# A change to a kernel

A Trainium2 kernel in raw Bass. Each change is traced through the code before it is run; then its result is given, and at the end why.

## The inputs

From the reference program:

~~~python
kernel_name = 'mk_gnn_ffn_d2_gnn_r8_2bf898'
~~~

The reference program's inputs, by name, type and shape:

~~~text
x: float32 [6250, 256]
src: int32 [106250]
dst: int32 [106250]
edge_attr_3: float32 [106250, 3]
L0_gnn_W: float32 [256, 256]
L0_gnn_a_src: float32 [8, 32]
L0_gnn_a_dst: float32 [8, 32]
L0_gnn_edge_W: float32 [256, 3]
L0_gnn_edge_b: float32 [256]
L0_gnn_bias: float32 [256]
L0_ffn_W_fx: float32 [256, 512]
L0_ffn_b_fx: float32 [512]
L0_ffn_W_x: float32 [256, 512]
L0_ffn_b_x: float32 [512]
L0_ffn_W_slice: float32 [64, 64]
L0_ffn_b_slice: float32 [64]
L0_ffn_W_q: float32 [64, 64]
L0_ffn_W_k: float32 [64, 64]
L0_ffn_W_v: float32 [64, 64]
L0_ffn_W_out: float32 [512, 256]
L0_ffn_b_out: float32 [256]
L0_ffn_temperature: float32 [1, 8, 1, 1]
L1_gnn_W_u: float32 [8, 256]
L1_gnn_b_u: float32 [8]
L1_gnn_W_v: float32 [8, 256]
L1_ffn_Wr: float32 [256, 8]
L1_ffn_br: float32 [8]
L1_ffn_ln_g: float32 [8, 256]
L1_ffn_ln_b: float32 [8, 256]
L1_ffn_W1: float32 [8, 256, 1024]
L1_ffn_b1: float32 [8, 1024]
L1_ffn_W2: float32 [8, 1024, 256]
L1_ffn_b2: float32 [8, 256]
~~~

## The kernel

This version passes the check below. Parts that the changes do not touch are left out, as marked.

~~~python
import numpy as np
import concourse.bass as bass
from concourse import mybir
from contextlib import ExitStack
F32 = mybir.dt.float32
BF16 = mybir.dt.bfloat16
I32 = mybir.dt.int32
ALU = mybir.AluOpType
ACT = mybir.ActivationFunctionType
AX = mybir.AxisListType.X
N = 6250
E = 106250
D = 256
H = 8
HD = D // H
P = 125
NT = N // P
# ... lines 18 to 20 left out
NPAD = QT * Q
# ... lines 22 to 26 left out
NB = 64
RW = D + 2 * H
RX = RW + D
MW = D + H
CMAX = (E // C + 3 * QT + 6 * WIN) // 4 * 4
WMAX = (E // (WIN * C) + 2 * QT + 8) // 4 * 4
# ... lines 33 to 36 left out
X = 8
# ... lines 38 to 42 left out
class Chain:
    def __init__(self, eng, sem, base=0):
        self.eng, self.sem, self.base, self.n = eng, sem, base, 0
    def link(self, ins, wait=True):
        ins.then_inc(self.sem, 1)
# ... lines 48 to 50 left out
    def wait(self, n=None):
        self.eng.wait_ge(self.sem, self.base + (self.n if n is None else n))
# ... lines 53 to 58 left out
def take(eng, sem):
    eng.wait_ge(sem, 1)
    eng.sem_inc(sem, -1)
# ... lines 62 to 66 left out
def peeled(eng, n, body):
    body(0, True)
    with eng.Fori(1, n) as u:
        body(u, False)
class Mem:
# ... lines 72 to 82 left out
    def sem(self, name):
        self.sems.append(self.nc.alloc_semaphore(name))
        return self.sems[-1]
class Norm:
    def __init__(self, m, name, p=P, nt=NT, unroll=5):
# ... lines 88 to 90 left out
    def tile(self, v, t, x):
        return v.bn_stats(self.st[:, bass.ds(t, 1), :].rearrange("p a c -> p (a c)"), x.rearrange("p a c -> p (a c)"))
    def statistics(self, eng, v, x):
        n = self.unroll
        with eng.Fori(0, self.nt // n) as u:
            for r in range(n):
                self.tile(v, n * u + r, x[:, bass.ds(n * u + r, 1), :])
    def variance(self, v, ch, done, ts=slice(None)):
# ... lines 99 to 107 left out
    def scales(self, v, ch, done, ts=slice(None)):
# ... lines 109 to 111 left out
def sort_nodes(nc, K, ins, dr):
    with ExitStack() as stack:
        m = Mem(nc, stack)
        J, R, RB, W, GT, PG, B = 2, 10, 5, 10, 10, 5, 2
        EJ = EP // J
        OHW = NT * NB
        PF = P // 16 * 16
        x = m.sb("p_x", [P, NT, D])
        row = m.sb("p_row", [P, RB, RW])
# ... lines 121 to 129 left out
        hot = wide[:, 0:OHW].rearrange("p (t b) -> p t b", b=NB)
        tot = wide[:, OHW:2 * OHW].rearrange("p (b t) -> p b t", b=NB)
        below = m.sb("p_below", [P, J, N], BF16)
        ones = m.sb("p_ones", [P, 1], BF16)
        node = m.sb("p_node", [P, NT])
        blk_i = m.sb("p_blk_i", [P, NT], I32)
        blk = m.sb("p_blk", [P, NT])
        cnt = m.sb("p_cnt", [P, NT])
        drow = m.sb("p_drow", [P, R, EJ], I32)
        rpf = m.sb("p_rpf", [P, NT])
        following = m.sb("p_following", [P, 1])
        zrow = m.sb("p_zrow", [NPAD - N, RX])
        wn = m.sb("p_wn", [128, 2, D])
        aa = m.sb("p_aa", [128, 2, 2])
        amask = m.sb("p_amask", [128, 4])
        ablk = m.sb("p_ablk", [128, 2, 2 * H])
        xn = m.sb("o_xn", [P, 2, D])
        xnT = m.sb("o_xnT", [128, 2, 2, P])
        deg = m.sb("o_deg", [P, NT])
        bkt = m.sb("o_bkt", [P, NT])
        exc = m.sb("o_exc", [P, NB, NT])
        rank = m.sb("o_rank", [P, NT, NB])
        posf = m.sb("o_posf", [P, NT])
        pos = m.sb("o_pos", [P, NT], I32)
        iota_q = m.sb("o_iota_q", [P, Q])
        tq = m.sb("o_tq", [P, NT])
        pq = m.sb("o_pq", [P, NT])
        at_q = m.sb("o_at_q", [P, B, PG, Q])
        at_t = m.sb("o_at_t", [P, B, PG, QT])
        vals = m.sb("o_vals", [P, B, PG, 3, QT])
        whole = m.sb("o_whole", [Q, 3, QT], I32)
        padc = m.sb("o_padc", [Q, 1])
        dmax = m.sb("o_dmax", [QT, 1])
        ci = m.sb("o_ci", [QT, 1], I32)
        cf = m.sb("o_cf", [QT, 1])
        c8 = m.sb("o_c8", [QT, 1])
        wf = m.sb("o_wf", [QT, 1])
        none = m.sb("o_none", [QT, 1])
        lastp = m.sb("o_lastp", [QT, 1])
        diag = m.sb("o_diag", [QT, QT])
        tail = m.sb("o_tail", [1, 4], I32)
        spare = m.sb("o_spare", [1, QT])
        deep = m.sb("o_deep", [1, QT])
        aim = m.sb("o_aim", [1, QT])
        reach = m.sb("o_reach", [1, QT])
        shallow = m.sb("o_shallow", [QT, 1])
        notlast = m.sb("o_notlast", [QT, 1])
        pT = [m.ps(f"o_pT{r}", [128, 2, 256]) for r in range(2)]
        pH = [m.ps(f"o_pH{r}", [P, 512]) for r in range(2)]
        pR = m.ps("o_pR", [Q, 512])
        pTt = m.ps("o_pTt", [P, 512])
        pM = m.ps("o_pM", [128, 512])
        pW = pM[:, 64:128].rearrange("p (k c) -> p k c", k=2)
        pD = pM[:, 128:256]
        pC = pM[0:1, 256:448].rearrange("p (a c) -> p a c", a=3)
        banks = (pH[0][:], pH[1][:], pTt[:], pR[0:P, :], pT[0][0:P, 0, :])
# ... lines 186 to 192 stand in the diff
        ablk_ok = m.sem("p_ablk_ok"); wa_ok = m.sem("p_wa_ok"); wx_ok = m.sem("p_wx_ok")
        rp_ok = m.sem("p_rp_ok"); next_in = m.sem("p_next_in"); pace = m.sem("p_pace")
        hot_ok = m.sem("o_hot_ok"); mm_ok = m.sem("o_mm_ok"); taken = m.sem("o_taken"); hot2 = m.sem("o_hot2"); placed = m.sem("o_placed")
        deg_ok = m.sem("o_deg_ok"); dT_ok = m.sem("o_dT_ok"); cnt_ok = m.sem("o_cnt_ok"); pre_ok = m.sem("o_pre_ok")
        xn_ok = m.sem("o_xn_ok"); t_ok = m.sem("o_t_ok"); xnT_ok = m.sem("o_xnT_ok"); h_ok = m.sem("o_h_ok")
# ... lines 198 to 204 stand in the diff
            @block.sync
            def _(sp):
                sp.dma_start(dst0[:], ins["dst"].rearrange("(p j e) -> p j e", p=P, j=J)[:, :, 0], allow_slow_non_contiguous=True).then_inc(d_in, 16)
                for l in lanes:
                    sp.dma_start(x[l, :, :], ins["x"].rearrange("(p t) c -> p t c", t=NT)[l, :, :]).then_inc(x_in, 16)
                for l in lanes:
                    sp.dma_start(srcw[l, :], ins["src"].rearrange("(p e) -> p e", p=P)[l, :]).then_inc(e_in, 16)
                    sp.dma_start(attrw[l, :, :].rearrange("p e c -> p (e c)"), ins["edge_attr_3"].rearrange("(p e) c -> p (e c)", p=P)[l, :]).then_inc(e_in, 16)
                sp.wait_ge(rec_made, 2)
                for l in lanes:
                    sp.dma_start(dr["rec"][0:E, :].rearrange("(p e) c -> p (e c)", p=P)[l, :].bitcast(F32), rec[l, :, :].rearrange("p e c -> p (e c)")).then_inc(rec_out, 16)
                sp.wait_ge(consts, 2)
                sp.dma_start(dr["rec"][E:E + WIN * C, :].rearrange("(o e) c -> o (e c)", o=1).bitcast(F32), zrow[0:1, 0:4 * WIN * C]).then_inc(rec_out, 16)
                sp.dma_start(dr["rows0"][N:NPAD, :], zrow[:, 0:RW]).then_inc(misc_out, 16)
                sp.dma_start(dr["own0"][N:NPAD, :], zrow[:]).then_inc(misc_out, 16)
                sp.dma_start(dr["rows1"][N:NPAD, 0:MW], zrow[:, MW:2 * MW]).then_inc(misc_out, 16)
                sp.dma_start(dr["rows1"][N:NPAD, MW:RW], zrow[:, D:MW]).then_inc(misc_out, 16)
                def kept(u):
                    for r in range(W):
                        sp.wait_ge(row_ok, W * u + (r + 1))
# ... lines 225 to 242 stand in the diff
                wide_iota(iota_n, N, 0, 0).then_inc(numbered, 1)
                pool.memset(ones[:], 1.0)
                wide_iota(node[:], NT, 0, NT)
                wide_iota(K["iota64"][:], NB, 0, 0)
                wide_iota(iota_q[:], Q, 0, 0)
                pool.iota(spare[:], pattern=[[3, QT]], base=CMAX, channel_multiplier=0, allow_small_or_imprecise_dtypes=True)
                pool.iota(padc[:], pattern=[[0, 1]], base=N - QL, channel_multiplier=1, allow_small_or_imprecise_dtypes=True)
                pool.memset(following[:], float(E))
                pool.memset(lastp[:], 1.0)
                pool.memset(K["ident"][:], 0.0)
                pool.memset(K["tri"][:], 1.0)
                pool.memset(K["ones"][:], 1.0)
                pool.memset(amask[:], 1.0)
                pool.memset(zrow[:], 0.0).then_inc(consts, 1)
                pool.wait_ge(consts, 1)
                pool.affine_select(out=K["ident"][:], in_=K["ident"][:], compare_op=ALU.not_equal, fill=1.0, base=0,
                                   pattern=[[-1, 128]], channel_multiplier=1)
                pool.affine_select(out=K["tri"][:], in_=K["tri"][:], compare_op=ALU.is_gt, fill=0.0, base=0,
                                   pattern=[[1, 128]], channel_multiplier=-1)
                pool.affine_select(out=padc[:], in_=padc[:], compare_op=ALU.is_ge, fill=0.0, base=-QL, pattern=[[0, 1]],
                                   channel_multiplier=1)
                pool.affine_select(out=lastp[:], in_=lastp[:], compare_op=ALU.is_ge, fill=0.0, base=1 - QT, pattern=[[0, 1]],
                                   channel_multiplier=1)
                pool.memset(zrow[:, D:D + H], -BIG)
                pool.affine_select(out=amask[:], in_=amask[:], compare_op=ALU.is_ge, fill=0.0, base=0,
                                   pattern=[[-HD, 4]], channel_multiplier=1).then_inc(consts, 1)
                pool.wait_ge(consts, 2)
                pool.affine_select(out=amask[:], in_=amask[:], compare_op=ALU.is_ge, fill=0.0, base=HD - 1,
                                   pattern=[[HD, 4]], channel_multiplier=-1).then_inc(consts, 1)
                dview = ins["dst"].rearrange("(b e) -> b e", e=EJ)
                for t in range(NT):
                    if t % GT == 0:
                        pool.wait_ge(idx_ok, t // GT + 1)
                    if t >= R:
                        pool.wait_ge(used, t - R + 1)
                    pool.indirect_dma_start(out=drow[:, t % R, :], out_offset=None, in_=dview,
                                            in_offset=bass.IndirectOffsetOnAxis(ap=blk_i[:, t:t + 1], axis=0)
                                            ).then_inc(landed[t % R], 16)
                pool.wait_ge(rp_ok, 1)
                pool.dma_start(following[0:P - 1, :], rpf[1:P, 0:1], allow_slow_non_contiguous=True).then_inc(next_in, 16)
            @block.vector
            def _(dve):
                v = nc.vector
                ch = Chain(dve, vch)
                def index(g):
                    ts = slice(g * GT, (g + 1) * GT)
                    dve.wait_ge(counted, (g + 1) * GT)
                    v.tensor_scalar(blk_i[:, ts], pN[g], -1.0, 0.0, ALU.add, ALU.max).then_inc(idx_ok, 1)
                    v.tensor_scalar(blk[:, ts], pN[g], -1.0, 0.0, ALU.add, ALU.max)
                def count(t):
                    dve.wait_ge(landed[t % R], 16 * (t // R) + 16)
                    return v.tensor_scalar(drow[:, t % R, :], drow[:, t % R, :], node[:, t:t + 1], 0.0, ALU.is_lt, ALU.add, accum_out=cnt[:, t:t + 1]).then_inc(used, 1)
                dve.wait_ge(d_in, 16)
                ch.link(v.tensor_copy(dst0f[:], dst0[:]))
                dve.wait_ge(numbered, 1)
# ... lines 298 to 303 stand in the diff
                for k in range(2):
                    for s in range(2):
                        last = v.tensor_scalar(ablk[:, k, s * H + 4 * k:s * H + 4 * k + 4], amask[:], aa[:, k, s:s + 1], None, ALU.mult)
                last.then_inc(ablk_ok, 1)
                dve.wait_ge(x_in, 32)
# ... lines 309 to 317 stand in the diff
                ch.link(v.memset(norm.a[:], 0.0))
                norm.variance(v, ch, stats)
                dve.wait_ge(e_in, 64)
                v.tensor_copy(rec[:, :, 0].bitcast(I32), srcw[:]).then_inc(rec_made, 1)
# ... lines 322 to 328 stand in the diff
                v.scalar_tensor_tensor(rpf[:], blk[:], float(EJ), cnt[:], ALU.mult, ALU.add).then_inc(rp_ok, 1)
                dve.wait_ge(rp_ok, 1)
                v.tensor_tensor(deg[:, 0:NT - 1], rpf[:, 1:NT], rpf[:, 0:NT - 1], ALU.subtract)
                dve.wait_ge(next_in, 16)
                ch.link(v.tensor_tensor(deg[:, NT - 1:NT], following[:], rpf[:, NT - 1:NT], ALU.subtract))
                ch.link(v.tensor_scalar(bkt[:], deg[:], float(NB - 1), None, ALU.min))
# ... lines 335 to 344 stand in the diff
                ch.link(v.tensor_tensor(exc[:].rearrange(flat), exc[:].rearrange(flat), tots, ALU.subtract))
                ch.link(v.tensor_tensor(rank[:], rank[:], exc[:].rearrange("p b t -> p t b"), ALU.add))
                ch.link(v.tensor_tensor(rank[:], rank[:], hot, ALU.mult))
                ch.link(v.reduce_sum(posf[:], rank[:], axis=AX))
                ch.link(v.tensor_copy(pos[:], posf[:]))
                ch.link(v.tensor_scalar(pos[:], pos[:], 7, None, ALU.arith_shift_right))
                ch.link(v.tensor_copy(tq[:], pos[:]))
                ch.link(v.scalar_tensor_tensor(pq[:], tq[:], -float(Q), posf[:], ALU.mult, ALU.add))
                for g in range(NT // PG):
                    b, ts = g % B, slice(g * PG, (g + 1) * PG)
                    if g >= B:
                        dve.wait_ge(placed, g - B + 1)
                    v.tensor_tensor(at_q[:, b, :, :], over(iota_q[:], 1, PG), over(pq[:, ts], 2, Q), ALU.is_equal)
                    ch.link(v.tensor_tensor(at_t[:, b, :, :], over(iota_q[:, 0:QT], 1, PG), over(tq[:, ts], 2, QT), ALU.is_equal))
                    for k, val in enumerate((node, rpf, deg)):
                        last = v.tensor_tensor(vals[:, b, :, k, :], at_t[:, b, :, :], over(val[:, ts], 2, QT), ALU.mult)
                    last.then_inc(hot2, 1)
                dve.wait_ge(placed, NT // PG)
                ch.link(v.tensor_scalar(whole[:].rearrange("q k t -> q (k t)"), pR[:, 0:3 * QT], 0.25, None, ALU.add))
                v.tensor_copy(K["deg"][:], whole[:, 2, :]).then_inc(deg_ok, 1)
                v.tensor_copy(K["pt"][:, 0:QT - 1, 0], whole[:, 0, 0:QT - 1])
                v.tensor_scalar(K["pt"][:, QT - 1, 0:1], whole[:, 0, QT - 1:QT], padc[:], None, ALU.add)
                v.tensor_copy(K["rp"][:], whole[:, 1, :])
                dve.wait_ge(dT_ok, 1)
                ch.link(v.reduce_max(dmax[:], pD[0:QT, :], axis=AX))
                ch.link(v.tensor_scalar(ci[:], dmax[:], float(C - 1), None, ALU.add))
                ch.link(v.tensor_scalar(ci[:], ci[:], CLOG, None, ALU.arith_shift_right))
                v.tensor_scalar(notlast[:], lastp[:], -1.0, 1.0, ALU.mult, ALU.add)
                ch.link(v.tensor_scalar(cf[:], ci[:], 3.0, None, ALU.max))
                v.tensor_scalar(c8[:], cf[:], float(WIN), None, ALU.min)
                ch.link(v.tensor_scalar(ci[:], cf[:], -1.0, None, ALU.add))
                ch.link(v.tensor_scalar(ci[:], ci[:], WLOG, None, ALU.arith_shift_right))
                ch.link(v.tensor_tensor(wf[:], ci[:], lastp[:], ALU.max))
                v.tensor_scalar(none[:], wf[:], 0.0, None, ALU.is_equal)
                v.scalar_tensor_tensor(shallow[:], cf[:], float(WIN - 1), notlast[:], ALU.is_lt, ALU.mult)
                v.tensor_scalar(dmax[:], cf[:], float(WIN), float(WIN), ALU.max, ALU.subtract)
                ch.link(v.memset(diag[:], 0.0))
                ch.link(v.tensor_scalar(diag[:], K["ident"][0:QT, 0:QT], dmax[:], float(C), ALU.mult, ALU.mult))
                dve.sem_inc(cnt_ok, 1)
                dve.wait_ge(pre_ok, 1)
                v.tensor_copy(K["cap"][:], pD[:, 0:QT])
                v.tensor_copy(K["ct"][:, 0:QT], pC[:, 0, 0:QT])
                v.tensor_copy(K["wt"][:, 0:QT + 3], pC[:, 1, 0:QT + 3])
                v.tensor_copy(K["end"][:], pC[:, 0, QT:QT + 1])
                ch.link(v.tensor_scalar(reach[:], pC[:, 2, 0:QT], -3.0, None, ALU.add))
                v.scalar_tensor_tensor(K["pl"][:], pC[:, 0, 0:QT], 8.0, reach[:], ALU.mult, ALU.add)
# ... lines 391 to 400 left out
            def _(act):
# ... lines 402 to 412 left out
                def normed(u, r):
                    tc = bass.ds(W * u + r, 1)
# ... lines 415 to 419 left out
                def rows(u, r, early):
# ... lines 421 to 424 left out
                    s.activation(row[:, r % RB, :], pH[r % 2][:, 0:RW], ACT.Copy).then_inc(row_ok, 1)
                def group(u, first, last_group):
                    for r in range(W):
                        if r < W - 1 or not last_group:
                            normed(u, r + 1)
                        turned(u, r)
                        if r > 0:
                            rows(u, r - 1, first and r - 1 < RB)
                    rows(u, W - 1, False)
                normed(0, 0)
                paired(act, NT // W, group)
            @block.tensor
            def _(pe):
                t_ = nc.tensor
                bl = below[:].rearrange("p j (n t) -> p j t n", t=NT)
                pe.wait_ge(consts, 1)
                pe.wait_ge(below_ok, J)
                for t in range(NT):
                    for j in range(J):
                        last = t_.matmul(pN[t // GT][:, t % GT:t % GT + 1], bl[:, j, t, :], ones[:], start=(j == 0), stop=(j == J - 1))
                    last.then_inc(counted, 1)
                pe.wait_ge(ablk_ok, 1)
                for i in range(2):
                    for k in range(2):
                        last = t_.matmul(pW[:, i, 0:2 * H], wn[:, k, i * 128:(i + 1) * 128], ablk[:, k, :], start=(k == 0), stop=(k == 1))
                last.then_inc(wa_ok, 1)
                def turn(t, b):
                    pe.wait_ge(xn_ok, t + 1)
                    for k in range(2):
                        last = t_.transpose(pT[b][:, k, 0:P], xn[:, b, k * 128:(k + 1) * 128], K["ident"][0:P, 0:P])
                    last.then_inc(t_ok, 1)
                def product(t, b, early):
                    pe.wait_ge(xnT_ok, t + 1)
                    if not early:
                        pe.sem_inc(pace, 1)
                        pe.wait_ge(row_ok, t - 1)
                    for k in range(2):
                        last = t_.matmul(pH[b][:, 0:D + 2 * H], xnT[:, b, k, :], wx[:, k, :], start=(k == 0), stop=(k == 1))
                    last.then_inc(h_ok, 1)
                def group(u, first, last_group):
                    for r in range(W):
                        if r < W - 1 or not last_group:
                            turn(W * u + (r + 1), (r + 1) % 2)
                        product(W * u + r, r % 2, first and r < 2)
                def ranks():
                    pe.wait_ge(hot_ok, 1)
                    for j, (a, b) in enumerate(cols):
# ... lines 472 to 479 stand in the diff
                    for i in range(PG):
                        last = t_.matmul(pR[:, 0:3 * QT], at_q[:, g % B, i, :], vals[:, g % B, i, :, :].rearrange("p k t -> p (k t)"),
                                         start=(g == 0 and i == 0), stop=(g == NT // PG - 1 and i == PG - 1))
                    last.then_inc(placed, 1)
                pe.wait_ge(wx_ok, 1)
# ... lines 485 to 492 stand in the diff
                    place(g)
                pe.wait_ge(deg_ok, 1)
                t_.transpose(pD[0:QT, :], K["deg"][:], K["ident"][:]).then_inc(dT_ok, 1)
                pe.wait_ge(cnt_ok, 1)
                t_.matmul(pC[:, 0, 0:QT + 1], cf[:], K["tri"][0:QT, 0:QT + 1], start=True, stop=True)
                t_.matmul(pC[:, 1, 0:QT + 1], wf[:], K["tri"][0:QT, 0:QT + 1], start=True, stop=True)
                t_.matmul(pC[:, 1, QT + 1:QT + 2], none[:], K["ones"][0:QT, 0:1], start=True, stop=True)
                t_.matmul(pC[:, 1, QT + 2:QT + 3], shallow[:], K["ones"][0:QT, 0:1], start=True, stop=True)
                t_.matmul(pC[:, 2, 0:QT], c8[:], K["ident"][0:QT, 0:QT], start=True, stop=True)
                t_.matmul(pD[:, 0:QT], K["ones"][0:QT, :], diag[:], start=True, stop=True).then_inc(pre_ok, 1)
def groups(eng, K):
    return eng.value_load(K["ct"][0:1, QT + 1:QT + 2], min_val=1, max_val=CMAX // 4 - 4)
FIRST = 33
def own_rows(pool, K, dr, dall, t, own_in):
    pool.indirect_dma_start(out=dall[:, t, :], out_offset=None, in_=dr["own0"],
                            in_offset=bass.IndirectOffsetOnAxis(ap=K["pt"][:, t, 0:1], axis=0)).then_inc(own_in, 16)
def windows(nc, K, ins, dr, m, dall, ew, recT, ew_in, own_in):
    T = lambda n: m.sem("x_" + n)
    GT = 7
    GS = QT // GT
    win = m.sb("x_win", [Q, QT, WIN * C, 4], I32)
    idx0 = m.sb("x_idx0", [Q, QT], I32)
    mk = m.sb("x_mk", [Q, GT, WIN * C])
    tailw = m.sb("x_tailw", [Q, WIN * C, 4], I32)
    more = m.sb("x_more", [Q, WIN * C, 4], I32)
    midx = m.sb("x_midx", [Q, 1], I32)
    shift = m.sb("x_shift", [Q, 1])
    kcur = m.sb("x_kcur", [Q, 1])
    left = m.sb("x_left", [Q, 1])
    mmk = m.sb("x_mmk", [Q, WIN * C])
    mdest = m.sb("x_mdest", [1, 1], I32)
    idx_ok = T("idx_ok"); win_in = [T(f"win_in{g}") for g in range(GS)]; masked = T("masked")
    all_put = T("all_put"); mid_out = T("mid_out")
    ew_zero = T("ew_zero"); zeroed = T("zeroed"); tail_ok = T("tail_ok"); tail_out = T("tail_out"); mch = T("mch"); pace = T("pace")
    kset = T("kset"); xch = T("xch"); midx_ok = T("midx_ok"); more_in = T("more_in"); more_ok = T("more_ok"); more_out = T("more_out"); stored = T("stored")
    count = lambda eng: eng.value_load(K["wt"][0:1, QT:QT + 1], min_val=1, max_val=WMAX)
    flat = lambda ap: ap.rearrange("p e c -> p (e c)")
    to_slots = lambda at: dr["slots"][:, bass.ds(at, WIN), :].rearrange("q a c -> q (a c)")
    chunks = win[:].rearrange("q t (w e) c -> q (t w) (e c)", e=C)
    S3 = 3
    xk = K["x"]
    wxT, extra = xk[0:G, 0:FH, :], FH
    wsl = xk[0:G, extra, 0:G]
    bx = xk[0:G, extra, G:G + FH]
    bsl, temp = xk[:, extra, 2 * G:3 * G], xk[:, extra, 3 * G:3 * G + FH]
# ... lines 538 to 545 left out
    def store(eng, who, mine):
# ... lines 547 to 549 left out
        piece = lambda to, of, put: eng.dma_start(dr["slots"][:, bass.ds(to, S3), :], chunks[:, bass.ds(of, S3), :]).then_inc(put, 16)
# ... lines 551 to 561 left out
        before = heads(0)
# ... lines 563 to 568 left out
    with nc.Block() as block:
        @block.gpsimd
        def _(pool):
# ... lines 572 to 580 left out
            with pool.Fori(0, count(pool)) as f:
# ... lines 582 to 587 left out
        def _(pe):
            t_ = nc.tensor
            pe.wait_ge(bxb_ok, 1)
            for h in range(FH):
                c = slice(h * G, (h + 1) * G)
# ... lines 593 to 597 left out
        def _(dve):
# ... lines 599 to 613 left out
            for g in range(GS):
                ts = slice(g * GT, (g + 1) * GT)
# ... lines 616 to 623 left out
            with dve.Fori(0, QT - t0) as u:
                t = nc.s_assert_within(u + t0, 0, QT - 1)
                lo = dve.value_load(K["wt"][0:1, bass.ds(t, 1)], min_val=0, max_val=WMAX - 1)
                hi = dve.value_load(K["wt"][0:1, bass.ds(t + 1, 1)], min_val=1, max_val=WMAX)
                tc = bass.ds(t, 1)
                v.memset(kcur[:], float(WIN * C)).then_inc(kset, 1)
                with dve.Fori(lo, hi) as f:
# ... lines 631 to 660 left out
        def _(sp):
# ... lines 662 to 669 left out
            with sp.Fori(0, QT - t0) as f:
                t = nc.s_assert_within(f + t0, 0, QT - 1)
                to = sp.value_load(K["dc"][0:1, bass.ds(t, 1)], min_val=0, max_val=CMAX + S3 * (QT - 1))
                sp.dma_start(dr["slots"][:, bass.ds(to, S3), :], chunks[:, bass.ds(WIN * t + S3, S3), :]).then_inc(mid_out, 16)
                sp.wait_ge(mid_out, 16 * f + 16)
                sp.sem_inc(pace, 1)
            with sp.Fori(0, count(sp)) as f:
# ... lines 677 to 682 left out
def graph(nc, K, ins, dr, layer):
# ... lines 684 to 687 left out
    with ExitStack() as stack:
        m = Mem(nc, stack)
        if first_layer:
            dall = m.sb(L + "dall", [Q, QT, RX])
            ew = m.sb(L + "ew", [128, C, D])
            recT = m.sb(L + "recT", [128, Q])
            ew_in = m.sem(L + "ew_in")
            own_in = m.sem(L + "own_in")
            with ExitStack() as s2:
                windows(nc, K, ins, dr, Mem(nc, s2), dall, ew, recT, ew_in, own_in)
        R = 4
        recs = m.sb(L + "recs", [Q, R, REC])
        rows = m.sb(L + "rows", [Q, R, C, RW])
# ... lines 701 to 721 left out
        S = lambda n: m.sem(L + n)
        rec_in = [S(f"rec_in{r}") for r in range(R)]; rows_in = [S(f"rows_in{r}") for r in range(R)]
# ... lines 724 to 726 left out
        wr_in = S("wr_in"); turn_ok = S("turn_ok"); turned_ok = S("turned_ok"); routed = S("routed"); kept = S("kept"); moved = S("moved")
# ... lines 728 to 731 left out
        def bounds(eng, t):
            return (eng.value_load(K["ct"][0:1, bass.ds(t, 1)], min_val=0, max_val=CMAX - 2 * WIN),
                    eng.value_load(K["lt"][0:1, bass.ds(t, 1)], min_val=2, max_val=CMAX - WIN))
        def by_tile(eng, body, end):
            def tile(t, lo, last):
                body(t, lo, True, False, False)
                with eng.Fori(lo + 1, last) as i:
# ... lines 739 to 742 left out
            with eng.Fori(1, QT - 1) as t:
                tile(t, *bounds(eng, t))
            end(tile(QT - 1, *bounds(eng, QT - 1)))
        with nc.Block() as block:
            @block.sync
            def _(sp):
                n2 = groups(sp, K)
                def load(u, r):
                    sp.dma_start(recs[:, r, :], dr["slots"][:, bass.ds(4 * u + r, 1), :].rearrange("q a c -> q (a c)").bitcast(F32)).then_inc(rec_in[r], 16)
# ... lines 752 to 754 left out
                for r in range(R):
# ... lines 756 to 758 left out
                with sp.Fori(0, n2 + (2 if first_layer else 1)) as u:
                    for r in range(R):
# ... lines 761 to 765 left out
                if first_layer:
                    for r in range(R):
                        sp.wait_ge(rec_in[r], 16 * (n2 + 3))
                        sp.sem_inc(pace, 1)
                else:
                    for r in range(R):
                        relay(n2 + 1, r)
            @block.gpsimd
            def _(pool):
                n2 = groups(pool, K)
                def gather(u, first):
                    for r in range(R):
# ... lines 778 to 792 left out
                with pool.Fori(spread, n2 + 2) as u:
                    gather(u, False)
            @block.tensor
            def _(pe):
                t_ = nc.tensor
                n2 = groups(pe, K)
                def transpose(u, r):
                    first = isinstance(u, int) and u == 0 and r == 0
                    u, r = u + r // R, r % R
# ... lines 802 to 823 left out
                def group(u, first):
                    for r in range(R):
# ... lines 826 to 835 left out
                def route(t):
                    pe.wait_ge(turned_ok, t + 1)
                    pe.sem_inc(pace, 1)
                    pe.wait_ge(kept, t + 1)
# ... lines 840 to 843 left out
                def body(t, i, opens, closes, ends):
# ... lines 845 to 847 left out
                    aggregate(i, bass.ds(i % 2, 1))
# ... lines 849 to 869 left out
            def _(act):
# ... lines 871 to 874 left out
                def lanes(t, i, opens):
                    to = prod[:].rearrange("p (c h) w -> p c h w", h=H)
                    if opens:
                        act.wait_ge(own_in, 16 * (t + 1))
                        act.sem_inc(pace, 1)
                        s.activation(to[:, :, :, HD + 1], over(row_of(dall[:, bass.ds(t, 1), D + H:RW]), 1, C), ACT.Copy)
                    take(act, rows_ok)
                    s.activation(to[:, :, :, HD], rows[:, bass.ds(i % R, 1), :, D:MW].rearrange("p a c w -> p (a c) w"), ACT.Copy).then_inc(lane_ok, 1)
# ... lines 883 to 890 left out
                def move(t):
                    act.wait_ge(x_ok, t + 1)
                    act.sem_inc(pace, 1)
                    s.activation(row_of(xk[:, bass.ds(t, 1), :]), fin[:], ACT.Copy).then_inc(moved, 1)
# ... lines 895 to 898 left out
                def keep(t):
                    act.wait_ge(routed, t + 2)
                    act.sem_inc(pace, 1)
                    s.activation(row_of(raw[:, bass.ds(t + 1, 1), :]), pG[:, 0:X], ACT.Copy).then_inc(kept, 1)
                def body(t, i, opens, closes, ends):
# ... lines 904 to 907 left out
                    if first_layer:
                        s.activation(by_chunk_head(msg[:, bass.ds(i % 2, 1), :, :])[:, :, :, HD], dd[:, 0:C * H].rearrange("p (c h) -> p c h", h=H), ACT.Exp)
                    s.activation(pp[:, 0:C * H], dd[:, 0:C * H], ACT.Exp).then_inc(pp_ok, 1)
                    if first_layer:
                        if not ends:
                            lanes(t + 1 if closes else t, i + 1, closes)
# ... lines 914 to 936 left out
                if first_layer:
# ... lines 938 to 940 left out
                    lanes(0, 0, True)
# ... lines 942 to 953 left out
            def _(dve):
# ... lines 955 to 959 left out
                def products(t, opens):
# ... lines 961 to 964 left out
                    own = row_of(dall[:, bass.ds(t, 1), 0:D])
# ... lines 966 to 970 left out
                def messages(i):
                    b2, b4 = bass.ds(i % 2, 1), bass.ds(i % R, 1)
# ... lines 973 to 982 left out
                def finish(t):
# ... lines 984 to 986 left out
                    if first_layer:
                        to = row_of(xk[:, bass.ds(t, 1), :])
                        fc.link(v.tensor_tensor(by_head(to), by_head(accf[:])[:, :, 0:HD], over(den[:], 2, HD), ALU.mult))
                        fc.link(v.tensor_tensor(to, to, row_of(dall[:, bass.ds(t, 1), RW:RX]), ALU.add))
                        fc.link(v.tensor_tensor(to, to, gb[:], ALU.add))
                        norm.tile(v, t, xk[:, bass.ds(t, 1), :]).then_inc(x_ok, 1)
                    else:
# ... lines 994 to 998 left out
                        fc.link(v.tensor_tensor(fin[:], fin[:], row_of(xk[:, bass.ds(t, 1), :]), ALU.add))
                        norm.tile(v, t, fin[:].unsqueeze(1)).then_inc(x_ok, 1)
                def body(t, i, opens, closes, ends):
# ... lines 1002 to 1007 left out
                    else:
                        ch = Chain(dve, cch)
                        take(dve, rows_ok)
                        ch.link(v.tensor_tensor(heads(sc), rows[:, bass.ds(i % R, 1), :, MW:RW].rearrange("p a c w -> p (a c) w"),
                                                over(row_of(sdst[:, bass.ds(t, 1), :]), 1, C), ALU.add))
# ... lines 1013 to 1048 left out
def paired(eng, n, body):
    body(0, True, False)
    with eng.Fori(1, n - 1) as u:
        body(u, False, False)
    body(n - 1, False, True)
def slice_ffn(nc, K, ins, dr):
    with ExitStack() as stack:
# ... lines 1056 to 1064 left out
        w_in = m.sem("f_w_in")
# ... lines 1066 to 1070 left out
        with ExitStack() as s2:
            m2 = Mem(nc, s2)
            T = lambda n: m2.sem("f0_" + n)
# ... lines 1074 to 1096 left out
        with ExitStack() as s2:
            m2 = Mem(nc, s2)
            T = lambda n: m2.sem("f1_" + n)
            XB, W = 6, 6
# ... lines 1101 to 1113 left out
            with nc.Block() as block:
# ... lines 1115 to 1157 left out
                def _(act):
                    s = nc.scalar
                    def normed(u, r, early):
                        tc = bass.ds(W * u + r, 1)
# ... lines 1162 to 1169 left out
                    def keep(u, r):
# ... lines 1171 to 1173 left out
                        s.activation(swT[:, :, bass.ds(t, 1), :].rearrange("p k a c -> p (k a) c"), pS[:, :, 0:Q], ACT.Copy).then_inc(swT_ok, 1)
# ... lines 1175 to 1232 left out
        with ExitStack() as s2:
            m2 = Mem(nc, s2)
            T = lambda n: m2.sem("f2_" + n)
# ... lines 1236 to 1254 left out
            hs = lambda h: slice(h * G, (h + 1) * G)
# ... lines 1256 to 1339 left out
        with ExitStack() as s2:
            m2 = Mem(nc, s2)
            T = lambda n: m2.sem("f3_" + n)
# ... lines 1343 to 1345 left out
            RB, PB, GT, LAG = 8, 4, 7, 10
            row = m2.sb("f3_row", [Q, RB, RW])
# ... lines 1348 to 1354 left out
            with nc.Block() as block:
# ... lines 1356 to 1404 left out
                def _(act):
                    s = nc.scalar
                    def root(g):
                        ts = slice(g * GT, (g + 1) * GT)
# ... lines 1409 to 1430 left out
                def _(dve):
# ... lines 1432 to 1439 left out
                    def ready(t):
                        dve.wait_ge(u_ok, t + 1)
                        v.tensor_copy(K["sdst"][:, t, :], pU[t % 2][:, H:2 * H])
                        v.tensor_tensor(row[:, t % RB, MW:RW], pU[t % 2][:, 0:H], bu[:, 0:H], ALU.add).then_inc(row_ok, 1)
                    for p in range(last_slot):
                        g = (p - GT - 2) // GT
                        if p >= GT + 2 and (p - GT - 2) % GT == 0 and g < ng:
                            dve.wait_ge(sq, g + 1)
                            norm.scales(v, ch, rst, slice(g * GT, (g + 1) * GT))
                        if p < QT:
                            update(p)
                            if p % GT == GT - 1:
                                dve.wait_ge(tile_ok, p + 1)
                                norm.variance(v, ch, stats, slice(p - GT + 1, p + 1))
# ... lines 1454 to 1457 left out
def experts(nc, K, ins, dr, out):
    with ExitStack() as stack:
# ... lines 1460 to 1470 left out
        w2_in = m.sem("e_w2_in")
        with ExitStack() as s2:
            m2 = Mem(nc, s2)
            T = lambda n: m2.sem("e0_" + n)
            x3 = K["x"]
            xall = m2.sb("e0_xall", [Q, QT, XW])
            GT = 7
# ... lines 1478 to 1488 left out
            rank = l2
            tot = lg[:].rearrange("p t e -> p (t e)").rearrange("p (e t) -> p e t", e=X)
# ... lines 1491 to 1505 left out
            B = 2
# ... lines 1507 to 1516 left out
            pR = m2.ps("e0_pR", [Q, 512])
            pC = m2.ps("e0_pC", [Q, 512])
            w_in = T("w_in"); x_out = T("x_out"); iotas = T("iotas")
# ... lines 1520 to 1523 left out
            with nc.Block() as block:
                @block.sync
                def _(sp):
# ... lines 1527 to 1534 left out
                    kept = dr["tok"][1:1 + NPAD, :].rearrange("(t q) c -> q t c", q=Q)
                    for g in range(QT // GT):
                        sp.wait_ge(row_ok, GT * (g + 1))
                        sp.dma_start(kept[:, g * GT:(g + 1) * GT, :], xall[:, g * GT:(g + 1) * GT, :]).then_inc(tok_out, 16)
# ... lines 1539 to 1541 left out
                def _(pe):
                    t_ = nc.tensor
                    for k in range(2):
                        last = t_.matmul(pW[:, 0:X], K["ones"][:], wr[:, k, :], start=(k == 0), stop=(k == 1))
# ... lines 1546 to 1549 left out
                    t_.matmul(pR[:, 0:F], K["tri"][:], full, start=True, stop=True)
                    t_.matmul(pR[:, F:F + X], K["tri"][0:QL, :], both[0:QL, QT - 1, :], start=True, stop=True)
                    t_.matmul(pC[:, 0:F], K["ones"][:], full, start=True, stop=True)
                    t_.matmul(pC[:, F:F + X], K["ones"][0:QL, :], both[0:QL, QT - 1, :], start=True, stop=True).then_inc(r_ok, 1)
# ... lines 1554 to 1581 left out
                def _(dve):
# ... lines 1583 to 1622 left out
                    v.tensor_copy(rank[:].rearrange("p t e -> p (t e)"), pR[:, 0:QT * X])
                    ch.link(v.tensor_copy(tot.rearrange("p e t -> p t e"), pC[:, 0:QT * X].rearrange("p (t e) -> p t e", e=X)))
                    fl = "p e t -> p (e t)"
                    ch.link(v.tensor_tensor_scan(exc[:].rearrange(fl), tot.rearrange(fl), tot.rearrange(fl), 0.0, ALU.add, ALU.max))
                    ch.link(v.tensor_tensor(exc[:].rearrange(fl), exc[:].rearrange(fl), tot.rearrange(fl), ALU.subtract))
                    ch.link(v.reduce_sum(cnt[:], tot, axis=AX))
# ... lines 1629 to 1635 left out
                    ch.link(v.tensor_tensor(rank[:], rank[:], exc[:].rearrange("p e t -> p t e"), ALU.add))
                    for k in range(2):
                        ch.link(v.tensor_tensor(tmp[:], rank[:], hot[k][:], ALU.mult))
# ... lines 1639 to 1644 left out
                    for j, (g, k) in enumerate(lists):
                        ts = slice(GT * g, GT * (g + 1))
# ... lines 1647 to 1665 left out
                def _(pool):
# ... lines 1667 to 1674 left out
                    for t in range(QT):
                        q = QL if t == QT - 1 else Q
                        pool.indirect_dma_start(out=out, out_offset=bass.IndirectOffsetOnAxis(ap=K["pt"][0:q, t, 0:1], axis=0),
                                                in_=x3[0:q, t, :], in_offset=None).then_inc(x_out, 16)
                    pool.wait_ge(x_out, 16 * QT)
        with ExitStack() as s2:
            m2 = Mem(nc, s2)
            T = lambda n: m2.sem("e1_" + n)
# ... lines 1683 to 1697 left out
            x_in = [T("x_in0"), T("x_in1")]; w1_in = [T("w1_in0"), T("w1_in1")]; xT_ps = T("xT_ps"); xT_ok = T("xT_ok")
            h_ok = T("h_ok"); g_ok = T("g_ok")
            y_ok = T("y_ok"); ys_ok = T("ys_ok"); y_out = T("y_out"); sch = T("sch"); pace = T("pace")
            at_ok = T("at_ok"); kept = T("kept"); wch = T("wch"); b_in = T("b_in")
            last_pair = lambda eng: eng.value_load(owner[0:1, MT:MT + 1], min_val=LEAST // 2 - 2, max_val=MT // 2 - 2) + 1
            def pairs_of_tiles(eng, n, body):
                body(0, True, False)
                with eng.Fori(1, n) as u:
                    body(u, False, False)
                body(n, False, True)
            def expert(eng, t):
                return eng.value_load(owner[0:1, bass.ds(t, 1)], min_val=0, max_val=X - 1)
            with nc.Block() as block:
                @block.sync
                def _(sp):
                    def weights(u, b):
                        e = expert(sp, 2 * u + b)
                        sp.dma_start(w1[:, b, :, :], ins["L1_ffn_W1"][bass.ds(e, 1), :, :].rearrange("a (k p) h -> p (a k) h", p=128)).then_inc(w1_in[b], 16)
# ... lines 1716 to 1725 left out
                def _(pool):
                    n = last_pair(pool)
                    def load(u, b):
                        t = 2 * u + b
                        if not (isinstance(t, int) and t < 2):
                            pool.wait_ge(xT_ps, t - 1)
                            pool.sem_inc(pace, 1)
                            pool.wait_ge(kept, t - 1)
# ... lines 1734 to 1737 left out
                        pool.indirect_dma_start(out=xs[:, b, :], out_offset=None, in_=dr["tok"],
                                                in_offset=bass.IndirectOffsetOnAxis(ap=at[b][:, 0:1], axis=0)).then_inc(x_in[b], 16)
# ... lines 1740 to 1755 left out
                    with pool.Fori(1, n - 1) as u:
# ... lines 1757 to 1762 left out
                def _(pe):
                    t_ = nc.tensor
                    def rows_turn(u, b):
                        t = 2 * u + b
                        pe.wait_ge(x_in[b], 16 * u + 16)
# ... lines 1768 to 1773 left out
                    def hidden(u, b):
# ... lines 1775 to 1779 left out
                        for c in range(2):
# ... lines 1781 to 1783 left out
                            for j in range(HK):
                                units = slice((c * HK + j) * 128, (c * HK + j + 1) * 128)
# ... lines 1786 to 1788 left out
                    def outputs(t, b, e):
# ... lines 1790 to 1792 left out
                        for k in range(KC):
# ... lines 1794 to 1796 left out
                            last = t_.matmul(pY[b][:], hT[:, b, k, :], w2[:, bass.ds(e, 1), k, :].rearrange("p a h -> p (a h)"), start=(k == 0), stop=(k == KC - 1))
# ... lines 1798 to 1811 left out
                def _(act):
                    s = nc.scalar
                    act.dma_start(b2.rearrange("q e h -> q (e h)"), ins["L1_ffn_b2"].rearrange("e h -> (e h)").unsqueeze(0).broadcast_to([Q, X * D])).then_inc(b_in, 16)
                    def affine(t, b):
# ... lines 1816 to 1820 left out
                        for k in range(2):
                            last = s.activation(xT[:, b, k, :], pX[:, k, :], ACT.Identity, bias=bl[:, bass.ds(e, 1), k], scale=gl[:, bass.ds(e, 1), k])
                        last.then_inc(xT_ok, 1)
                    def units(t, b):
# ... lines 1825 to 1828 left out
                        for c in range(2):
                            act.wait_ge(h_ok, 2 * t + (c + 1))
                            act.sem_inc(pace, 1)
                            for j in range(HK):
                                last = s.activation(hT[:, b, c * HK + j, :], pH[b][c][:, j, :], ACT.Gelu, bias=b1[:, bass.ds(e, 1), c * HK + j])
# ... lines 1834 to 1846 left out
                def _(dve):
                    v = nc.vector
                    def keep(u, b):
                        t = 2 * u + b
                        dve.wait_ge(x_in[b], 16 * u + 16)
                        if not (isinstance(u, int) and u == 0):
                            dve.sem_inc(pace, 1)
                        tc = bass.ds(t, 1)
# ... lines 1855 to 1859 left out
                        v.scalar_tensor_tensor(wgt[:, b:b + 1], xs[:, b, D + 1:D + 2], first_of[:, tc], wsec[:, b:b + 1], ALU.mult, ALU.add).then_inc(kept, 1)
                        v.tensor_copy(at[b][:], lst[:, bass.ds(t + 2, 1)]).then_inc(at_ok, 1)
                    def group(u, first, last_group):
                        for b in range(2):
# ... lines 1864 to 1871 left out
                            v.tensor_tensor(ys[:, b, :], pY[b][:], flat(b2[:, bass.ds(e, 1), :]), ALU.add).then_inc(sch, 1)
# ... lines 1873 to 1885 left out
def layouts(inputs):
    T = np.ascontiguousarray
# ... lines 1888 to 1894 left out
def program(nc, ins, out):
    with ExitStack() as stack:
        m = Mem(nc, stack)
        K = {"ident": m.sb("k_ident", [128, 128]), "tri": m.sb("k_tri", [128, 128]), "ones": m.sb("k_ones", [128, 128]),
             "iota64": m.sb("k_iota64", [128, NB]), "pt": m.sb("k_pt", [Q, QT, 4], I32), "rp": m.sb("k_rp", [Q, QT]),
# ... lines 1900 to 1903 left out
        dr = {"rows0": scratch("rows0", (NPAD, RW)), "own0": scratch("own0", (NPAD, RX)), "rows1": scratch("rows1", (NPAD, RW)),
# ... lines 1905 to 1941 left out
~~~

## The check

Each version is built for the chip and then run in the instruction-level simulator with its race detector on. The run must end, and the outputs must be finite and agree with the reference within bounds. A version can fail by a data race, a semaphore race, a deadlock, NaN or inf, wrong values, a read of memory that it has not written, or a refusal by the build. The simulator fills memory that was never written with NaN and refuses most reads of bytes that still belong to an earlier tile.

## Change 1, to the kernel above

~~~diff
--- before.py
+++ after.py
@@ -186,7 +186,7 @@
         pN = [bank[:, 0:GT] for bank in banks]
         rstd, nbias = norm.rstd, norm.nbias
         x_in = m.sem("p_x_in"); e_in = m.sem("p_e_in"); w_in = m.sem("p_w_in"); d_in = m.sem("p_d_in")
-        rec_made = m.sem("p_rec_made"); rec_out = m.sem("p_rec_out"); misc_out = m.sem("p_misc_out"); x_out = m.sem("p_x_out")
+        rec_made = m.sem("p_rec_made"); rec_out = m.sem("p_rec_out"); misc_out = m.sem("p_misc_out"); x_out = m.sem("p_x_out"); rank_ps = m.sem("o_rank_ps"); rank_taken = m.sem("o_rank_taken")
         numbered = m.sem("p_numbered"); consts = m.sem("p_consts"); below_ok = m.sem("p_below_ok"); counted = m.sem("p_counted")
         idx_ok = m.sem("p_idx_ok"); landed = [m.sem(f"p_landed{r}") for r in range(R)]; used = m.sem("p_used")
         vch = m.sem("p_vchain"); stats = m.sem("p_stats"); sq = m.sem("p_sqrt"); rst = m.sem("p_rstd_ok")
@@ -198,7 +198,6 @@
         row_ok = m.sem("o_row_ok"); row_out = [m.sem(f"o_row_out{j}") for j in range(RB)]
         rows0 = dr["rows0"][0:N, :].rearrange("(p t) c -> p t c", t=NT)
         own0 = dr["own0"][0:N, :].rearrange("(p t) c -> p t c", t=NT)
-        UR = 3
         cols = [(a, min(a + 8, NT)) for a in range(0, NT, 8)]
         lanes = (slice(0, PF), slice(PF, P))
         with nc.Block() as block:
@@ -225,18 +224,16 @@
                         for l in lanes:
                             sp.dma_start(rows0[l, bass.ds(W * u + r, 1), :].rearrange("p a c -> p (a c)"), row[l, r % RB, :]).then_inc(row_out[r % RB], 16)
                             sp.dma_start(own0[l, bass.ds(W * u + r, 1), 0:RW].rearrange("p a c -> p (a c)"), row[l, r % RB, :]).then_inc(row_out[r % RB], 16)
-                with sp.Fori(0, UR) as u:
+                sp.wait_ge(x_in, 32)
+                with sp.Fori(0, NT // W) as u:
                     kept(u)
-                sp.wait_ge(x_in, 32)
-                for l in lanes:
-                    sp.dma_start(own0[l, :, RW:RX], x[l, :, :]).then_inc(x_out, 16)
-                with sp.Fori(UR, NT // W) as u:
-                    kept(u)
+                    for l in lanes:
+                        sp.dma_start(own0[l, bass.ds(W * u, W), RW:RX], x[l, bass.ds(W * u, W), :]).then_inc(x_out, 16)
                 for j in range(RB):
                     sp.wait_ge(row_out[j], 64 * (NT // RB))
                 sp.wait_ge(rec_out, 48)
                 sp.wait_ge(misc_out, 64)
-                sp.wait_ge(x_out, 32)
+                sp.wait_ge(x_out, 32 * (NT // W))
             @block.gpsimd
             def _(pool):
                 wide_iota = lambda ap, n, base, mul: pool.iota(ap, pattern=[[1, n]], base=base, channel_multiplier=mul, allow_small_or_imprecise_dtypes=True)
@@ -298,6 +295,16 @@
                 for j in range(J):
                     v.tensor_scalar(below[:, j, :], iota_n, dst0f[:, j:j + 1], None, ALU.is_gt).then_inc(below_ok, 1)
                 index(0)
+                index(1)
+                for t in range(4):
+                    count(t)
+                index(2)
+                for t in range(4, 7):
+                    count(t)
+                index(3)
+                index(4)
+                for t in range(7, 14):
+                    count(t)
                 dve.wait_ge(w_in, 64)
                 dve.wait_ge(consts, 3)
                 ch.link(v.memset(ablk[:], 0.0))
@@ -309,9 +316,7 @@
                 half = NT // 2
                 for t in range(half):
                     norm.tile(v, t, x[:, t:t + 1, :])
-                for g in range(1, NT // GT):
-                    index(g)
-                for t in range(R):
+                for t in range(14, 24):
                     count(t)
                 for t in range(half, NT):
                     norm.tile(v, t, x[:, t:t + 1, :])
@@ -322,7 +327,7 @@
                 v.tensor_copy(rec[:, :, 1:4], attrw[:]).then_inc(rec_made, 1)
                 dve.wait_ge(sq, 1)
                 norm.scales(v, ch, rst)
-                for t in range(R, NT):
+                for t in range(24, NT):
                     count(t)
                 dve.sem_inc(used, 1)
                 dve.wait_ge(used, NT + 1)
@@ -335,10 +340,12 @@
                 v.tensor_tensor(hot, over(bkt[:], 2, NB), over(K["iota64"][0:P, :], 1, NT), ALU.is_equal).then_inc(hot_ok, 1)
                 for j, (a, b) in enumerate(cols):
                     w = (b - a) * NB
+                    dve.wait_ge(rank_ps, j + 1)
+                    v.tensor_copy(rank[:, a:b, :].rearrange("p t b -> p (t b)"), pR[0:P, 0:w]).then_inc(rank_taken, 1)
                     dve.wait_ge(mm_ok, j + 1)
-                    v.tensor_copy(rank[:, a:b, :].rearrange("p t b -> p (t b)"), pR[0:P, 0:w])
                     v.tensor_copy(tot[:, :, a:b].rearrange("p b t -> p t b"), pTt[:, 0:w].rearrange("p (t b) -> p t b", b=NB)).then_inc(taken, 1)
                 dve.wait_ge(taken, len(cols))
+                dve.wait_ge(rank_taken, len(cols))
                 flat = "p b t -> p (b t)"
                 tots = wide[:, OHW:2 * OHW]
                 ch.link(v.tensor_tensor_scan(exc[:].rearrange(flat), tots, tots, 0.0, ALU.add, ALU.max))
@@ -472,8 +479,10 @@
                         h = wide[:, a * NB:b * NB]
                         w = (b - a) * NB
                         if j:
+                            pe.wait_ge(rank_taken, j)
+                        t_.matmul(pR[0:P, 0:w], K["tri"][0:P, 0:P], h, start=True, stop=True).then_inc(rank_ps, 1)
+                        if j:
                             pe.wait_ge(taken, j)
-                        t_.matmul(pR[0:P, 0:w], K["tri"][0:P, 0:P], h, start=True, stop=True)
                         t_.matmul(pTt[:, 0:w], K["ones"][0:P, 0:P], h, start=True, stop=True).then_inc(mm_ok, 1)
                 def place(g):
                     pe.wait_ge(hot2, g + 1)
@@ -485,8 +494,8 @@
                 turn(0, 0)
                 group(0, True, False)
                 group(1, False, False)
+                ranks()
                 group(2, False, False)
-                ranks()
                 group(3, False, False)
                 group(4, False, True)
                 for g in range(NT // PG):
~~~

### Trace

1. Hunks in diff order.
   - Two semaphores are added, `rank_ps` and `rank_taken`.
   - `UR` is dropped.
   - On sync, the single pair of `x_out` DMAs becomes a pair per trip of a five-trip loop, and the final wait becomes `32 * (NT // W)`.
   - On vector, `index(1..4)` and `count(0..13)` move ahead of `dve.wait_ge(w_in, 64)` and `dve.wait_ge(consts, 3)`. The mid-norm block becomes `count(14..23)`, and the later loop starts at 24.
   - The rank copy gets its own wait and increment (banks `pR`, `pTt`).
   - On tensor, the `pR` matmul gets its own wait and increment, and `ranks()` moves ahead of `group(2)`.

2. New semaphores. Names `o_rank_ps` and `o_rank_taken` do not occur elsewhere in the printed lines. The printed list of this stage is roughly seventy semaphores including ten `landed` and the `row_out` set, against the 256 on the core, of which some are reserved. The printed lines that used `UR` were only the two sync loops, both replaced. The unprinted scalar lines cannot be checked for it.

3. Sync loop, coverage. NT = 6250 // 125 = 50 and W = 10, so there are five trips. Trip 0 copies x columns 0..9, trip 2 copies 20..29, trip 4 copies 40..49. Source and destination are both [lane, 10, 256] with lanes 0..111 and 112..124. All 50 columns are written once. The destination columns are `RW:RX`, while `kept` writes `0:RW` and the pad DMA writes rows N and up, so no bytes overlap.

4. Sync loop, counts and source. Each trip adds 2 x 16 = 32, and five trips give 160, which equals `32 * (NT // W)`. The only printed wait on `x_out` is for this full total, so a partial count from overlapping DMAs cannot satisfy it. Who writes x before the read? The two loads add 32 to `x_in`, and `sp.wait_ge(x_in, 32)` now stands before the loop. The printed vector and scalar lines only read x afterwards, and the end wait holds the block until all reads are done.

5. Could the moved `x_in` wait or the merged loop stall sync? The loads are issued by the same queue earlier without a prior wait. `kept(u)` waits for `row_ok`, as before. The DMAs after it wait for nothing. Sync stays free to issue the `row_out` DMAs that scalar needs.

6. Vector, `index(g)`. It waits `counted >= 10(g+1)`. Tensor runs all 50 counting columns after `consts >= 1` and `below_ok >= J`, before its wait for `ablk_ok`. Vector has issued both `below` instructions before `index(0)`. So `index(4)`, needing 50, is reachable without `ablk_ok`, and no cycle forms. Banks: `index(1)` reads `pH[1]` at counted 20 while tensor writes `pTt`. `index(2)` reads `pTt` while tensor writes `pR`. `index(3)` reads `pR` while `pT[0]` is written. At `index(4)` tensor has finished counting and goes on only to `pM`. Every pair is in distinct banks. Reuse of `pT[0]` by `turn(0, 0)` needs `xn_ok`, which follows the statistics that vector computes later.

7. Vector, `count` before `consts >= 3`. It reads `node[:, t:t + 1]`, and `node` is filled after the iota that increments `numbered`, so `numbered` alone does not cover it. Is the read unordered? `index(0)` waited for `counted >= 10`, and tensor waited for `consts >= 1` first. That increment is on the `zrow` memset, later on the same Pool stream than the `node` iota. Each Q7 core takes its shares in order and completion requires all eight cores, by the Trainium skill's GPSIMD page, so `node` has landed. A second path exists through `landed`: Pool waited `consts >= 2` before issuing gathers. `drow` is filled by the gather awaited. No other constant is read in `count`.

8. Gather ring, R = 10. Gathers 0..9 need only `idx_ok >= 1`; `count(0..3)` and `count(4..6)` wait for `landed[0..6] >= 16`. Gather 10 needs `idx_ok >= 2` and `used >= 1`; gather 13 needs `used >= 4`. Vector has issued `index(1)` and counts 0..6 before waiting for them. `count(10)` waits `landed[0] >= 32`, met by gathers 0 and 10. `count(23)` needs gather 23, which needs `used >= 14` and `idx_ok >= 3`: both given. `count(49)` needs gather 49, with `used >= 40` and `idx_ok >= 5`. The ranges 0..3, 4..6, 7..13, 14..23, 24..49 cover 0..49 once, so `used` reaches 50, plus one makes NT + 1. Two gathers never share an outstanding `landed` semaphore, because gather t+10 needs `used >= t+1`.

9. `index(g)` writes `blk_i` columns 10g..10g+9 while Pool may read earlier columns for gathers in flight. The columns are disjoint, and a group's gathers wait for its `idx_ok`. `blk` is read only after the `used >= 51` wait, with the many `count` completions following its writes.

10. Ranks handshake. `cols` has seven entries, the last (48, 50) with w = 128, others 512 columns, exactly one bank.
   - j = 0: tensor writes `pR` and increments `rank_ps` to 1, then writes `pTt` and `mm_ok` reaches 1. Vector waits for 1, reads `pR`, `rank_taken` = 1, waits `mm_ok`, reads `pTt`, `taken` = 1.
   - j = 1: tensor waits `rank_taken >= 1` before `pR`, and `taken >= 1` before `pTt`. Vector may read `pTt` while tensor writes `pR`, in different banks.
   - j = 6: waits are 6 and 6, increments reach 7. Vector then waits `taken` and `rank_taken` for 7.
   
   Increments sit on the engine instructions themselves, so they mean completion. The first uses of `pR` and `pTt` follow `hot_ok`, which follows `index(2)` and `index(3)` on vector. `place` waits for `hot2`, set after all the copies.

11. Does the `tot` copy disturb the matmul operand `h`? `h` lies in `wide` columns 0..3199 and `tot` starts at 3200, so they are disjoint.

12. `ranks()` before `group(2)`: does `hot_ok` need tensor work from group 2 on? Vector's path to it goes through gathers, `stats`/`sq` with scalar, `rp_ok` and Pool's `following` DMA. Scalar issues the square root before the rows it normalises. `xn_ok` 21 and its `turn(20, 0)` are done at the end of group 1, and `product(20)` follows ranks. Its operands sit in `xnT`, `wx` and `pH`, none touched by ranks. Scalar and sync merely idle meanwhile, and vector's printed lines never wait for `h_ok` or `row_ok`. The bodies of `variance` and `scales` are unprinted, but the printed vector lines show no such wait. The cycle suspicion finds no edge.

13. Weighing. No step ends in a fault. The riskiest new access is `count(0)` reading `node` ahead of `consts >= 3`; `dve.wait_ge(counted, (g + 1) * GT)` behind tensor's `pe.wait_ge(consts, 1)` closes it. Next is the split `pR`/`pTt` handover, closed by `pe.wait_ge(rank_taken, j)`. The forecast is that the version passes.

Verdict before the run: it passes the check (chance of passing: 90 in 100).

### Result

The version passed the check.

## Why change 1 passed

A near version failed with a data race:

~~~text
PsumBankConflict: PSUM bank conflict (core 0): DVE READ(o_pR) and the earlier PE WRITE(o_pR) both use PSUM bank 4, partitions 0-31, and nothing orders them: the earlier instruction is PE instruction #189 and engine DVE is only synchronized with PE instructions through #188.
Prior Instruction I-1595 :  PE Matmult out=[dt.float32@o_pR_set+256:[[512, 125], [1, 256]]] in=[dt.float32@p_wide_set+256:[[6400, 125], [1, 256]], dt.float32@k_tri_set:[[128, 125], [1, 125]]] start_tensor_calc=True stop_tensor_calc=True tile_size=(128, 128) tile_position=(0, 0) 
[cut]
~~~

From that version to this one:

~~~diff
--- before.py
+++ after.py
@@ -187,5 +187,5 @@
         rstd, nbias = norm.rstd, norm.nbias
         x_in = m.sem("p_x_in"); e_in = m.sem("p_e_in"); w_in = m.sem("p_w_in"); d_in = m.sem("p_d_in")
-        rec_made = m.sem("p_rec_made"); rec_out = m.sem("p_rec_out"); misc_out = m.sem("p_misc_out"); x_out = m.sem("p_x_out")
+        rec_made = m.sem("p_rec_made"); rec_out = m.sem("p_rec_out"); misc_out = m.sem("p_misc_out"); x_out = m.sem("p_x_out"); rank_ps = m.sem("o_rank_ps"); rank_taken = m.sem("o_rank_taken")
         numbered = m.sem("p_numbered"); consts = m.sem("p_consts"); below_ok = m.sem("p_below_ok"); counted = m.sem("p_counted")
         idx_ok = m.sem("p_idx_ok"); landed = [m.sem(f"p_landed{r}") for r in range(R)]; used = m.sem("p_used")
@@ -199,6 +199,5 @@
         rows0 = dr["rows0"][0:N, :].rearrange("(p t) c -> p t c", t=NT)
         own0 = dr["own0"][0:N, :].rearrange("(p t) c -> p t c", t=NT)
-        cols = [(a, min(a + 4, NT)) for a in range(0, NT, 4)]
-        half_of = lambda j, w: slice(256 * (j % 2), 256 * (j % 2) + w)
+        cols = [(a, min(a + 8, NT)) for a in range(0, NT, 8)]
         lanes = (slice(0, PF), slice(PF, P))
         with nc.Block() as block:
@@ -342,8 +341,10 @@
                 for j, (a, b) in enumerate(cols):
                     w = (b - a) * NB
+                    dve.wait_ge(rank_ps, j + 1)
+                    v.tensor_copy(rank[:, a:b, :].rearrange("p t b -> p (t b)"), pR[0:P, 0:w]).then_inc(rank_taken, 1)
                     dve.wait_ge(mm_ok, j + 1)
-                    v.tensor_copy(rank[:, a:b, :].rearrange("p t b -> p (t b)"), pR[0:P, half_of(j, w)])
-                    v.tensor_copy(tot[:, :, a:b].rearrange("p b t -> p t b"), pTt[:, half_of(j, w)].rearrange("p (t b) -> p t b", b=NB)).then_inc(taken, 1)
+                    v.tensor_copy(tot[:, :, a:b].rearrange("p b t -> p t b"), pTt[:, 0:w].rearrange("p (t b) -> p t b", b=NB)).then_inc(taken, 1)
                 dve.wait_ge(taken, len(cols))
+                dve.wait_ge(rank_taken, len(cols))
                 flat = "p b t -> p (b t)"
                 tots = wide[:, OHW:2 * OHW]
@@ -478,8 +479,10 @@
                         h = wide[:, a * NB:b * NB]
                         w = (b - a) * NB
-                        if j > 1:
-                            pe.wait_ge(taken, j - 1)
-                        t_.matmul(pR[0:P, half_of(j, w)], K["tri"][0:P, 0:P], h, start=True, stop=True)
-                        t_.matmul(pTt[:, half_of(j, w)], K["ones"][0:P, 0:P], h, start=True, stop=True).then_inc(mm_ok, 1)
+                        if j:
+                            pe.wait_ge(rank_taken, j)
+                        t_.matmul(pR[0:P, 0:w], K["tri"][0:P, 0:P], h, start=True, stop=True).then_inc(rank_ps, 1)
+                        if j:
+                            pe.wait_ge(taken, j)
+                        t_.matmul(pTt[:, 0:w], K["ones"][0:P, 0:P], h, start=True, stop=True).then_inc(mm_ok, 1)
                 def place(g):
                     pe.wait_ge(hot2, g + 1)
~~~

The easiest place to break was the reuse of `pR` and `pTt` in `ranks()`. A width of 8 × 64 = 512 fp32 columns fills a whole bank, so each matmul must wait until the previous copy has drained its bank. `pe.wait_ge(rank_taken, j)` holds the `pR` matmul of trip j until copy j-1 is complete. `pe.wait_ge(taken, j)` does the same for `pTt`. In the other direction `rank_ps` and `mm_ok` order each read after its write. Within `ranks()`, while vector copies `pTt`, tensor may write only `pR`, which is another bank.

The near version split each bank into 256-column halves and waited only `if j > 1`, for `taken` at j - 1. At j = 1 tensor wrote `o_pR_set+256` with nothing ordering it against vector's read of the first half. The message names PE #189 against a DVE synchronised through #188, which is likely trip 0's `pTt` matmul. It reports bank 4, partitions 0-31.

Deciding rule: PSUM must be guarded by bank and quadrant, not by address; two engines may not touch one bank and quadrant together even at disjoint columns. The Trainium skill's PSUM page states this, and the message enforces it.

On a chip. No chip run of this version is shown, and a pass in the simulator leaves that open.

The trace in hindsight. The forecast was right. Step 10 decided it: it gave each bank its own pair of waits and noted that vector may read `pTt` while tensor writes `pR`.

One count is false. Step 2's "roughly seventy semaphores" is 55 from the printed lines, with ten `landed` and five `row_out`; the conclusion stands.

Step 12's "Scalar issues the square root before the rows" rests on left-out scalar lines, as does step 6's reliance on `xn_ok` following the statistics. Step 2 left the unseen lines on `UR` open. The passing run settles all three for the checker.

Step 13 ranks `count(0)` above the `pR`/`pTt` handover, while the near version's run failed in the handover.

To carry over. When a PSUM ping-pong between TensorE and VectorE is re-cut, check that each matmul waits for the last read of its whole bank, since column halves of one bank are not separate buffers.
